# A change to a kernel

A Trainium2 kernel in Tile. Each change is traced through the code before it is run; then its result is given, and at the end why.

## The inputs

From the reference program:

~~~python
kernel_name = 'mk_adj_resnorm_d2_adj_128_c4e846'
def setup_inputs(seed: int = 0):
    np.random.seed(seed)
    _w = jnp.asarray
    def _rec_inputs():
        import jax
        import jax.numpy as jnp
        _gk = jax.random.key(seed)
        x = -0.0003929 + 0.9999 * jax.random.normal(jax.random.fold_in(_gk, 1), (16, 1024, 128), jnp.float32)
        _a = jax.random.bernoulli(jax.random.fold_in(_gk, 2), 0.015625, (1024, 1024))
        _a = jnp.logical_or(_a, jnp.swapaxes(_a, -1, -2))
        _a = jnp.logical_or(_a, jnp.eye(1024, dtype=bool))
        _af = _a.astype(jnp.float32)
        _af = _af * jax.random.uniform(jax.random.fold_in(_gk, 3), (1024, 1024), jnp.float32, 0.05, 0.00012207)
        adj = _af
        return x, adj
    x, adj = _rec_inputs()
    def _L0_gnn_setup():
        import jax, jax.numpy as jnp
        import numpy as np
        key = jax.random.key(seed)
        k1, k2, k3, k4 = jax.random.split(key, 4)
        B, N, F_in, F_out = (16, 8192, 128, 128)
        x = jax.random.normal(k1, (B, N, F_in), dtype=jnp.float32)
        adj = jax.random.uniform(k2, (N, N), dtype=jnp.float32) / N
        stdv = 1.0 / np.sqrt(F_in)
        weight = jax.random.uniform(k3, (F_in, F_out), dtype=jnp.float32, minval=-stdv, maxval=stdv)
        bias = jax.random.uniform(k4, (F_out,), dtype=jnp.float32, minval=-stdv, maxval=stdv)
        return {'x': x, 'adj': adj, 'weight': weight, 'bias': bias}
    _L0_gnn_all = _L0_gnn_setup()
    _L0_gnn_in = {k: v for k, v in _L0_gnn_all.items() if k in ('weight', 'bias', )}
    del _L0_gnn_all
    def _L1_gnn_setup():
        import jax, jax.numpy as jnp
        import numpy as np
        B, N, D = (32, 1024, 128)
        TIME_STEP = 5
        key = jax.random.key(seed)
        ks = jax.random.split(key, 12)
        s2 = 1.0 / np.sqrt(2 * D)
        s1 = 1.0 / np.sqrt(D)
        return {'input': jax.random.normal(ks[0], (B, N, D), jnp.float32), 'in_matrix': jax.random.uniform(ks[1], (N, N), jnp.float32), 'out_matrix': jax.random.uniform(ks[2], (N, N), jnp.float32), 'w3_w': jax.random.normal(ks[3], (D, 2 * D), jnp.float32) * s2, 'w3_b': jnp.zeros((D,), jnp.float32), 'u3_w': jax.random.normal(ks[4], (D, D), jnp.float32) * s1, 'u3_b': jnp.zeros((D,), jnp.float32), 'w4_w': jax.random.normal(ks[5], (D, 2 * D), jnp.float32) * s2, 'w4_b': jnp.zeros((D,), jnp.float32), 'w5_w': jax.random.normal(ks[6], (D, 2 * D), jnp.float32) * s2, 'w5_b': jnp.zeros((D,), jnp.float32), 'u5_w': jax.random.normal(ks[7], (D, D), jnp.float32) * s1, 'u5_b': jnp.zeros((D,), jnp.float32), 'time_step': TIME_STEP}
    _L1_gnn_all = _L1_gnn_setup()
    _L1_gnn_in = {k: v for k, v in _L1_gnn_all.items() if k in ('w3_w', 'w3_b', 'u3_w', 'u3_b', 'w4_w', 'w4_b', 'w5_w', 'w5_b', 'u5_w', 'u5_b', )}
    del _L1_gnn_all
    return {
        "x": x,
        "adj": adj,
        "L0_gnn_weight": _L0_gnn_in["weight"],
        "L0_gnn_bias": _L0_gnn_in["bias"],
        "L1_gnn_w3_w": _L1_gnn_in["w3_w"],
        "L1_gnn_w3_b": _L1_gnn_in["w3_b"],
        "L1_gnn_u3_w": _L1_gnn_in["u3_w"],
        "L1_gnn_u3_b": _L1_gnn_in["u3_b"],
        "L1_gnn_w4_w": _L1_gnn_in["w4_w"],
        "L1_gnn_w4_b": _L1_gnn_in["w4_b"],
        "L1_gnn_w5_w": _L1_gnn_in["w5_w"],
        "L1_gnn_w5_b": _L1_gnn_in["w5_b"],
        "L1_gnn_u5_w": _L1_gnn_in["u5_w"],
        "L1_gnn_u5_b": _L1_gnn_in["u5_b"],
    }
~~~

## The kernel

This version passes the check below.

~~~python
from contextlib import ExitStack
import concourse.bass as bass
import concourse.tile as tile
from concourse import mybir
from concourse.bass import ts
from concourse.masks import make_identity
from concourse._compat import with_exitstack
F32 = mybir.dt.float32
AF = mybir.ActivationFunctionType
ALU = mybir.AluOpType
EPS = 1e-5
STEPS = 5
QUAD = 4
@with_exitstack
def kernel_body(
    ctx: ExitStack,
    tc: tile.TileContext,
    x: bass.AP,
    adj: bass.AP,
    w0: bass.AP,
    b0: bass.AP,
    w3_w: bass.AP,
    w3_b: bass.AP,
    u3_w: bass.AP,
    u3_b: bass.AP,
    w4_w: bass.AP,
    w4_b: bass.AP,
    w5_w: bass.AP,
    w5_b: bass.AP,
    u5_w: bass.AP,
    u5_b: bass.AP,
    out: bass.AP,
):
    nc = tc.nc
    B, N, D = x.shape
    P = 128
    C = N // P
    HALF = N // 2
    QT = N // 4
    CH = C // 2
    assert D == P and N == 1024 and B % QUAD == 0
    NQ = B // QUAD
    PSUM = bass.MemoryType.PSUM
    const = ctx.enter_context(tc.tile_pool(name="const", bufs=1))
    work = ctx.enter_context(tc.tile_pool(name="work", bufs=1))
    dram = ctx.enter_context(tc.tile_pool(name="dram", bufs=1, space=bass.MemoryType.DRAM))
    ps_m = ctx.enter_context(tc.tile_pool(name="ps_m", bufs=1, space=PSUM))
    ps_g = ctx.enter_context(tc.tile_pool(name="ps_g", bufs=3, space=PSUM))
    rows = const.tile([P, QUAD, C, D], F32, name="rows")
    hid = const.tile([P, QUAD, N], F32, name="hid")
    agg = const.tile([P, QUAD, N], F32, name="agg")
    tsum = const.tile([P, 4, 2, CH, D], F32, name="tsum")
    first = const.tile([P, 2, N], F32, name="first")
    hvs = const.tile([P, 2, HALF], F32, name="hvs")
    inner = [const.tile([P, 4, 2, 2, D], F32, name=f"inner{i}") for i in range(2)]
    ypad = [const.tile([P, C, D], F32, name=f"ypad{i}") for i in range(2)]
    z_of = [tsum[:, i].rearrange("p k c d -> p (k c d)") for i in (1, 0)]
    rh_of = [tsum[:, i].rearrange("p k c d -> p (k c d)") for i in (2, 3)]
    hid_rows = hid.rearrange("p b (c d) -> p b c d", c=C)
    saved = dram.tile([B, P, N], F32, name="saved")
    seeded = [ps_m.tile([P, HALF], F32, name=f"seeded{i}") for i in range(2)]
    pb = ps_m.tile([P, HALF], F32, name="pb")
    def bank(name):
        return ps_g.tile([P, HALF], F32, tag="g", name=name)
    def as_rows(b, src):
        return src[b].rearrange("(p c) d -> p c d", c=C)
    def load(q, dst, src_of, ks=range(QUAD)):
        for k in ks:
            nc.sync.dma_start(dst[:, k], src_of(q * QUAD + k))
    def x_rows(b):
        return as_rows(b, x)
    def saved_rows(b):
        return saved[b].rearrange("p (c d) -> p c d", c=C)
    adj_rows = adj.rearrange("(p c) m -> c p m", c=C)
    raws = [agg[:, c] if c < CH else hid[:, c - CH] for c in range(C)]
    for c in range(CH):
        (nc.sync if c % 2 == 0 else nc.scalar).dma_start(raws[c], adj_rows[c])
    load(0, rows, x_rows, (0, 1))
    for c in range(CH, C):
        (nc.sync if c % 2 == 0 else nc.scalar).dma_start(raws[c], adj_rows[c])
    load(0, rows, x_rows, (2, 3))
    ident = const.tile([P, P], F32, name="ident")
    make_identity(nc, ident)
    blk = [const.tile([P, 2, CH, HALF], F32, name=f"a{i}") for i in range(2)]
    s1 = const.tile([P, CH, HALF], F32, name="s1")
    s2 = const.tile([P, CH, HALF], F32, name="s2")
    s4 = const.tile([P, CH, HALF], F32, name="s4")
    outer = {
        1: blk[0][:, 0], 2: blk[0][:, 1], 3: s4, 4: blk[1][:, 1], 5: s1, 6: s2, 7: blk[1][:, 0],
    }
    e12 = const.tile([P, 2, 4, 2, QT], F32, name="e12")
    extra = {n: const.tile([P, 3, 2, QT], F32, name=f"e{n}") for n in range(3, 8)}
    extra.update({1: e12[:, 0], 2: e12[:, 1]})
    def quarter(n, i, j):
        return outer[n][:, 2 * j : 2 * j + 2, ts(i, QT)]
    left = {}
    for n in outer:
        e = extra[n]
        left[n] = {
            1: quarter(n, 0, 0), 2: quarter(n, 0, 1), 3: e[:, 2], 4: quarter(n, 1, 1),
            5: e[:, 0], 6: e[:, 1], 7: e[:, 3] if n < 3 else quarter(n, 1, 0),
        }
    def left_sums(a11, a12, a21, a22, s1, s2, s3, s4):
        nc.vector.tensor_add(s1, a21, a22)
        nc.vector.tensor_sub(s2, s1, a11)
        nc.vector.tensor_sub(s4, a12, s2)
        nc.vector.tensor_sub(s3, a11, a21)
    def inner_left(n):
        lt = left[n]
        left_sums(lt[1], lt[2], quarter(n, 1, 0), lt[4], lt[5], lt[6], lt[7], lt[3])
    def inner_left_12():
        a = [[blk[0][:, :, 2 * j : 2 * j + 2, ts(i, QT)] for j in range(2)] for i in range(2)]
        left_sums(*a[0], *a[1], e12[:, :, 0], e12[:, :, 1], e12[:, :, 3], e12[:, :, 2])
    def turn_adj(c):
        cols = raws[c].rearrange("p (q k) -> p k q", k=C)
        i, at = divmod(c, CH)
        for j in range(2):
            pt = bank(f"pt_adj_{c}_{j}")
            pt3 = pt.rearrange("p (k q) -> p k q", k=CH)
            for k in range(CH):
                nc.tensor.transpose(pt3[:, k, :], cols[:, j * CH + k, :], ident)
            dst = blk[i][:, j, :, ts(at, P)]
            if j == 0 and i == 0:
                nc.vector.tensor_copy(dst, pt3)
            else:
                nc.scalar.copy(dst, pt3)
    for t in (pb, *seeded):
        for k in range(CH):
            nc.tensor.matmul(t[:, ts(k, P)], ident, ident, start=(k == 0), stop=True,
                             skip_group_check=True)
    for c in range(CH):
        turn_adj(c)
    inner_left_12()
    w0_sb = const.tile([P, D], F32, name="w0_sb")
    b0_bc = const.tile([P, D], F32, name="b0_bc")
    bias = const.tile([P, 8], F32, name="bias")
    bz = const.tile([P, 1], F32, name="bz")
    br = const.tile([P, 1], F32, name="br")
    bh = const.tile([P, 1], F32, name="bh")
    power = const.tile([P, C], F32, name="power")
    nc.vector.memset(power, -0.5)
    w_t = {n: const.tile([P, D], F32, name=f"{n}_t") for n in ("w3", "w4", "w5", "u3", "u5")}
    def layer0_weights():
        nc.scalar.dma_start(w0_sb, w0)
        nc.scalar.dma_start(
            b0_bc, bass.AP(tensor=b0.tensor, offset=b0.offset, ap=[[0, P], [1, D]])
        )
    def layer1_weights():
        for j, v in enumerate((w3_b, w4_b, w5_b, u3_b, u5_b)):
            nc.scalar.dma_start(bias[:, j : j + 1], v[:, None])
        nc.vector.tensor_add(bz, bias[:, 0:1], bias[:, 3:4])
        nc.vector.tensor_add(br, bias[:, 1:2], bias[:, 3:4])
        nc.vector.tensor_add(bh, bias[:, 2:3], bias[:, 4:5])
        for n, (name, w) in enumerate(
            (("w3", w3_w), ("w4", w4_w), ("w5", w5_w), ("u3", u3_w), ("u5", u5_w))
        ):
            raw = hvs[:, n % 2]
            nc.scalar.dma_start(raw[:, : w.shape[1]], w)
            if w.shape[1] == 2 * D:
                nc.vector.tensor_add(raw[:, :D], raw[:, :D], raw[:, D : 2 * D])
            pt = bank(f"pt_{name}")
            nc.tensor.transpose(pt[:, :P], raw[:, :D], ident)
            nc.vector.tensor_copy(w_t[name], pt[:, :P])
    def layernorm(y, tag):
        stats = work.tile([P, C, 6], F32, tag="stats", bufs=2, name=f"stats_{tag}")
        mv = work.tile([P, C, 2], F32, tag="mv", bufs=2, name=f"mv_{tag}")
        for c in range(C):
            nc.vector.bn_stats(stats[:, c, :], y[:, c, :])
            nc.vector.bn_aggr(mv[:, c, :], stats[:, c, :])
        rstd = work.tile([P, C], F32, tag="rstd", bufs=2, name=f"rstd_{tag}")
        nc.vector.tensor_scalar(rstd, mv[:, :, 1], EPS, None, ALU.add)
        nc.gpsimd.tensor_tensor(rstd, rstd, power, ALU.pow)
        shift = work.tile([P, C], F32, tag="shift", bufs=2, name=f"shift_{tag}")
        nc.vector.scalar_tensor_tensor(shift, mv[:, :, 0], -1.0, rstd, ALU.mult, ALU.mult)
        for c in range(C):
            nc.scalar.activation(
                y[:, c, :], y[:, c, :], AF.Identity,
                bias=shift[:, c : c + 1], scale=rstd[:, c : c + 1],
            )
    def inner_sums(xs, dst):
        nc.vector.tensor_sub(dst[0], xs(0, 1), xs(0, 0))
        nc.vector.tensor_sub(dst[1], xs(1, 1), dst[0])
        nc.vector.tensor_sub(dst[2], xs(1, 1), xs(0, 1))
        nc.vector.tensor_sub(dst[3], xs(1, 0), dst[1])
    def blocks_of(src, ns):
        halves = src.rearrange("p b (h j c) d -> p b h j c d", h=2, j=2)
        if ns == (1, 2):
            return lambda j, k: halves[:, k, :, j]
        if ns == (3,):
            return lambda j, k: halves[:, 2 + k, 1:2, j]
        at = {(6, 7): slice(1, 3), (5, 4): slice(0, 4, 3)}[ns]
        return lambda j, k: tsum[:, at, k, 2 * j : 2 * j + 2]
    def sums_of(src, ns):
        t = inner[0 if ns in ((1, 2), (6, 7)) else 1]
        inner_sums(blocks_of(src, ns), [t[:, i, : len(ns)] for i in range(4)])
    def outer_sums(src):
        lo, hi = src[:, 0:2], src[:, 2:4]
        nc.vector.tensor_sub(tsum[:, 0], hi[:, :, :CH], lo[:, :, :CH])
        nc.vector.tensor_sub(tsum[:, 1], hi[:, :, CH:], tsum[:, 0])
        nc.vector.tensor_sub(tsum[:, 2], hi[:, :, CH:], hi[:, :, :CH])
        nc.vector.tensor_sub(tsum[:, 3], lo[:, :, CH:], tsum[:, 1])
    def chain(tag, src, ns, results, hooks, order=(1, 5, 6, 2, 7, 3, 4)):
        xs = blocks_of(src, ns)
        t = inner[0 if ns in ((1, 2), (6, 7)) else 1]
        w = len(ns) * QT
        right = {
            1: xs(0, 0), 2: xs(1, 0), 3: xs(1, 1), 4: t[:, 3], 5: t[:, 0], 6: t[:, 1], 7: t[:, 2],
        }
        def flat(t):
            return t[:, :w].rearrange("p (o q) -> p o q", o=len(ns))
        pa = ps_m.tile([P, HALF], F32, tag="a", name=f"pa_{tag}")
        pc = ps_m.tile([P, HALF], F32, tag="c", name=f"pc_{tag}")
        fa, fb, fc = flat(pa), flat(pb), flat(pc)
        x11, x12, x21, x22 = results(0, 0), results(0, 1), results(1, 0), results(1, 1)
        after = {
            1: lambda: nc.scalar.copy(fb, fa),
            5: lambda: nc.scalar.copy(x22, fc),
            6: lambda: nc.scalar.copy(x12, fb),
            2: lambda: nc.scalar.copy(x11, fa),
            7: lambda: nc.vector.tensor_add(x22, fb, x22),
            3: lambda: nc.vector.tensor_add(x12, fc, x12),
            4: lambda: nc.scalar.copy(x21, fb),
        }
        bank_of = {1: pa, 2: pa, 5: pc, 3: pc, 6: pb, 7: pb, 4: pb}
        for a in order:
            for hook in hooks.get(a, ()):
                hook()
            for o, n in enumerate(ns):
                for c in range(2):
                    nc.tensor.matmul(
                        bank_of[a][:, ts(o, QT)], right[a][:, o, c, :], left[n][a][:, c, :],
                        start=(a in (1, 5) and o == 0 and c == 0), stop=(c == 1),
                        skip_group_check=True,
                    )
            after[a]()
        for hook in hooks.get("end", ()):
            hook()
    def aggregate(tag, src, hooks):
        c12 = agg[:, 2:4, :HALF]
        room = src.rearrange("p b c d -> p b (c d)")
        def two(t):
            return t.rearrange("p (k n) -> p k n", k=2)
        def into(t):
            v = t.rearrange("p o (k i n) -> p o k i n", k=2, i=2)
            return lambda i, k: v[:, :, k, i]
        chain(f"12_{tag}", src, (1, 2), into(first), hooks.get(12, {}))
        sums_of(src, (6, 7))
        nc.vector.tensor_add(agg[:, 0:2, :HALF], two(first[:, 0]), two(first[:, 1]))
        chain(
            f"3_{tag}", src, (3,), lambda i, k: agg[:, 2 + k : 3 + k, ts(i, QT)], hooks.get(3, {}),
        )
        sums_of(src, (5, 4))
        p6, p7, p5, p4 = (room[:, k] for k in range(4))
        chain(f"67_{tag}", src, (6, 7), into(room[:, 0:2]), hooks.get(67, {}))
        nc.vector.tensor_add(p6, p6, first[:, 0])
        nc.vector.tensor_add(p7, p7, p6)
        nc.vector.tensor_add(c12, c12, two(p6))
        chain(
            f"54_{tag}", src, (5, 4), into(room[:, 2:4]), hooks.get(54, {}),
            order=(1, 5, 6, 2, 7, 4, 3),
        )
        for dst, a, b in ((0, p7, p4), (1, p7, p4), (2, p7, p5), (3, p7, p5)):
            cols = ts(dst % 2, HALF)
            nc.vector.tensor_add(agg[:, dst, HALF:], a[:, cols], b[:, cols])
            if dst >= 2:
                nc.vector.tensor_add(agg[:, dst, :HALF], agg[:, dst, :HALF], p5[:, cols])
    def project(q, k, y):
        b = q * QUAD + k
        for h in range(2):
            po = seeded[h]
            po3 = po.rearrange("p (k d) -> p k d", k=CH)
            nc.scalar.copy(po3, b0_bc[:, None, :].broadcast_to([P, CH, D]))
            for c in range(CH):
                nc.tensor.matmul(
                    po3[:, c, :], agg[:, k, ts(h * CH + c, P)], w0_sb, start=False, stop=True,
                    skip_group_check=True,
                )
            nc.vector.tensor_add(y[:, ts(h, CH), :], po3, y[:, ts(h, CH), :])
        layernorm(y, f"0_{b}")
        nc.sync.dma_start(saved_rows(b), y)
    def gate_half(tag, k, h):
        z, rh = z_of[k % 2], rh_of[k % 2]
        cols = ts(h, HALF)
        pu = bank(f"pu_{tag}_{k}_{h}")
        pz = seeded[h]
        nc.tensor.matmul(
            pu, w_t["u3"], hid[:, k, cols], start=True, stop=True, skip_group_check=True
        )
        nc.scalar.copy(pz, pu)
        nc.tensor.matmul(
            pu, w_t["w4"], agg[:, k, cols], start=False, stop=True, skip_group_check=True
        )
        nc.scalar.activation(rh[:, cols], pu, AF.Sigmoid, bias=br)
        nc.vector.tensor_mul(rh[:, cols], rh[:, cols], hid[:, k, cols])
        nc.tensor.matmul(
            pz, w_t["w3"], agg[:, k, cols], start=False, stop=True, skip_group_check=True
        )
        nc.scalar.activation(z[:, cols], pz, AF.Sigmoid, bias=bz)
    def gates(tag, k):
        for h in range(2):
            gate_half(tag, k, h)
    def update(tag, k):
        z, rh = z_of[k % 2], rh_of[k % 2]
        for h in range(2):
            cols = ts(h, HALF)
            ph = bank(f"ph_{tag}_{k}_{h}")
            nc.tensor.matmul(ph, w_t["w5"], agg[:, k, cols], start=True, stop=False)
            nc.tensor.matmul(ph, w_t["u5"], rh[:, cols], start=False, stop=True)
            hv = hvs[:, h]
            nc.scalar.activation(hv, ph, AF.Tanh, bias=bh)
            nc.vector.tensor_sub(hv, hv, hid[:, k, cols])
            nc.vector.tensor_mul(hv, hv, z[:, cols])
            nc.vector.tensor_add(hid[:, k, cols], hid[:, k, cols], hv)
    def turn(name, src):
        pt = bank(name)
        pt3 = pt.rearrange("p (k q) -> p k q", k=CH)
        for c in range(CH):
            nc.tensor.transpose(pt3[:, c, :], src(c), ident)
        return pt3
    def back_to_rows(tag, k):
        for h in range(2):
            pt = turn(f"pt_{tag}_{k}_{h}", lambda c: hid[:, k, ts(h * CH + c, P)])
            nc.scalar.copy(rows[:, k, ts(h, CH), :], pt)
    def to_hidden(q, k):
        for h in range(2):
            pt = turn(f"pt0_{q}_{k}_{h}", lambda c: rows[:, k, h * CH + c, :])
            nc.scalar.copy(hid[:, k, ts(h, HALF)], pt.rearrange("p k q -> p (k q)"))
    def finish(q, k):
        b = q * QUAD + k
        y = ypad[k % 2]
        nc.sync.dma_start(y, saved_rows(b))
        for h in range(2):
            pt = turn(f"pt1_{b}_{h}", lambda c: hid[:, k, ts(h * CH + c, P)])
            nc.vector.tensor_add(y[:, ts(h, CH), :], pt, y[:, ts(h, CH), :])
        layernorm(y, f"1_{b}")
        nc.sync.dma_start(as_rows(b, out), y)
    def call(f, *args):
        return lambda: f(*args)
    def projections(q):
        room = rooms[q % 2]
        ys = [ypad[0], ypad[1], room[:, 0], room[:, 1]]
        for k in (2, 3):
            nc.sync.dma_start(ys[k], x_rows(q * QUAD + k))
        return {a: [call(project, q, k, ys[k])] for k, a in enumerate((5, 2, 3, "end"))}
    rooms = [rows, hid_rows]
    sums_of(rows, (1, 2))
    def rest_of_left():
        for c in range(CH, C):
            turn_adj(c)
        left_sums(outer[1], outer[2], outer[7], outer[4], s1, s2, outer[7], s4)
        inner_left(3)
        sums_of(rows, (3,))
        outer_sums(rows)
        inner_left(6)
        inner_left(7)
        layer0_weights()
    for q in range(NQ):
        room = rooms[q % 2]
        hooks = {}
        if q == 0:
            hooks[12] = {2: [rest_of_left]}
            hooks[67] = {1: [call(inner_left, 5), call(inner_left, 4)]}
        else:
            sums_of(room, (1, 2))
            sums_of(room, (3,))
            outer_sums(room)
            hooks[12] = projections(q - 1)
        if q == 1:
            hooks[67] = {2: [layer1_weights]}
        def fetch(q=q):
            for k in range(2):
                nc.sync.dma_start(ypad[k], x_rows(q * QUAD + k))
            if q + 1 < NQ:
                load(q + 1, rooms[(q + 1) % 2], x_rows)
            else:
                load(0, rows, saved_rows)
        hooks.setdefault(67, {})[7] = [fetch]
        aggregate(f"x{q}", room, hooks)
    for q in range(NQ):
        for s in range(STEPS):
            tag = f"{q}_{s}"
            if s == 0:
                if q > 0:
                    load(q, rows, saved_rows)
                sums_of(rows, (1, 2))
                sums_of(rows, (3,))
                outer_sums(rows)
                if q == 0:
                    hooks = {12: projections(NQ - 1)}
                else:
                    hooks = {12: {
                        a: [call(finish, q - 1, k)] for k, a in ((1, 5), (2, 2), (3, 3))
                    }}
                hooks[3] = {6: [call(to_hidden, q, 0)], 7: [call(to_hidden, q, 1)]}
                hooks[67] = {6: [call(to_hidden, q, 2)], 7: [call(to_hidden, q, 3)]}
                hooks[54] = {}
            else:
                def rest(tag=tag):
                    back_to_rows(tag, 3)
                    sums_of(rows, (3,))
                    outer_sums(rows)
                hooks = {12: {6: [call(back_to_rows, tag, 2)], 7: [rest]}, 54: {}}
            hooks[54][4] = [call(gate_half, tag, 0, 0)]
            aggregate(tag, rows, hooks)
            last = s == STEPS - 1
            back = finish if last else back_to_rows
            at = q if last else f"{q}_{s + 1}"
            gate_half(tag, 0, 1)
            gates(tag, 1)
            update(tag, 0)
            gates(tag, 2)
            update(tag, 1)
            back(at, 0)
            gates(tag, 3)
            update(tag, 2)
            if not last:
                back(at, 1)
                sums_of(rows, (1, 2))
            update(tag, 3)
    for k in (1, 2, 3):
        finish(NQ - 1, k)
_INS = [
    "x", "adj", "L0_gnn_weight", "L0_gnn_bias",
    "L1_gnn_w3_w", "L1_gnn_w3_b", "L1_gnn_u3_w", "L1_gnn_u3_b", "L1_gnn_w4_w", "L1_gnn_w4_b",
    "L1_gnn_w5_w", "L1_gnn_w5_b", "L1_gnn_u5_w", "L1_gnn_u5_b",
]
_OUTS = [((16, 1024, 128), "float32")]
def kernel(**inputs):
    import numpy as _np
    import concourse.bacc as _bacc
    import concourse.tile as _tile
    from concourse import mybir as _mybir
    from concourse.bass_utils import run_bass_kernel_spmd as _run
    nc = _bacc.Bacc("TRN2", target_bir_lowering=False, num_devices=1)
    arrays, args = {}, []
    for name in _INS:
        a = _np.ascontiguousarray(inputs[name])
        arrays[f"in_{name}_dram"] = a
        args.append(nc.dram_tensor(f"in_{name}_dram", a.shape, _mybir.dt.from_np(a.dtype), kind="ExternalInput").ap())
    for i, (shape, dtype) in enumerate(_OUTS):
        dt = _mybir.dt.from_np(_np.dtype(dtype))
        args.append(nc.dram_tensor(f"out_{i}_dram", shape, dt, kind="ExternalOutput").ap())
    with _tile.TileContext(nc) as tc:
        kernel_body(tc, *args)
    r = _run(nc, [arrays], core_ids=[0])
    got = tuple(r.results[0][f"out_{i}_dram"] for i in range(len(_OUTS)))
    return got[0]
~~~

## The check

Each version is built for the chip and then run in the instruction-level simulator with its race detector on. The run must end, and the outputs must be finite and agree with the reference within bounds. A version can fail by a data race, a semaphore race, a deadlock, NaN or inf, wrong values, a read of memory that it has not written, or a refusal by the build. The simulator fills memory that was never written with NaN and refuses most reads of bytes that still belong to an earlier tile. Tile gives a tile its slot at its first write; tiles of one tag take their slots in the order in which the code first writes them, while other ready work may be reordered; a deadlock over slots is found when the kernel is built. The race detector takes semaphore waits and drains, with what follows from them, as order. Queue order serves between TensorE's matmuls and transposes, except in the row-tile case below; on another engine it does not order a compute instruction's write after an earlier compute instruction's read, whatever the distance. It also counts as data races, when nothing orders them, two engines on one PSUM bank and 32-partition quadrant, reads included; two matmuls from different row tiles of one tiling mode into one bank and quadrant; and two Pool instructions in which different Q7 cores both read or both write the same 16 partitions, the cores being counted from each operand's start partition. A wait on an engine's compute instruction covers its earlier compute instructions. Most reads of SBUF or PSUM bytes last written under another tensor's name are refused, padding included.

## Change 1, to the kernel above

~~~diff
--- before.py
+++ after.py
@@ -141,42 +141,49 @@
     nc.vector.memset(power, -0.5)
     w_t = {n: const.tile([P, D], F32, name=f"{n}_t") for n in ("w3", "w4", "w5", "u3", "u5")}
     def layer0_weights():
-        nc.scalar.dma_start(w0_sb, w0)
-        nc.scalar.dma_start(
-            b0_bc, bass.AP(tensor=b0.tensor, offset=b0.offset, ap=[[0, P], [1, D]])
-        )
+        nc.sync.dma_start(w0_sb, w0)
+        nc.sync.dma_start(b0_bc, bass.AP(tensor=b0.tensor, offset=b0.offset, ap=[[0, P], [1, D]]))
+    raw_of = {
+        "w3": (w3_w, hvs[:, 0, : 2 * D]), "w4": (w4_w, hvs[:, 0, 2 * D :]),
+        "w5": (w5_w, hvs[:, 1, : 2 * D]), "u3": (u3_w, hvs[:, 1, 2 * D : 3 * D]),
+        "u5": (u5_w, hvs[:, 1, 3 * D :]),
+    }
+    def load_layer1_weights():
+        for j, v in enumerate((w3_b, w4_b, w5_b, u3_b, u5_b)):
+            nc.sync.dma_start(bias[:, j : j + 1], v[:, None])
+        for w, raw in raw_of.values():
+            nc.sync.dma_start(raw, w)
     def layer1_weights():
-        for j, v in enumerate((w3_b, w4_b, w5_b, u3_b, u5_b)):
-            nc.scalar.dma_start(bias[:, j : j + 1], v[:, None])
-        nc.vector.tensor_add(bz, bias[:, 0:1], bias[:, 3:4])
+        tc.keep_in_program_order(nc.vector.tensor_add(bz, bias[:, 0:1], bias[:, 3:4]))
         nc.vector.tensor_add(br, bias[:, 1:2], bias[:, 3:4])
         nc.vector.tensor_add(bh, bias[:, 2:3], bias[:, 4:5])
-        for n, (name, w) in enumerate(
-            (("w3", w3_w), ("w4", w4_w), ("w5", w5_w), ("u3", u3_w), ("u5", u5_w))
-        ):
-            raw = hvs[:, n % 2]
-            nc.scalar.dma_start(raw[:, : w.shape[1]], w)
+        for name, (w, raw) in raw_of.items():
             if w.shape[1] == 2 * D:
-                nc.vector.tensor_add(raw[:, :D], raw[:, :D], raw[:, D : 2 * D])
+                tc.keep_in_program_order(
+                    nc.vector.tensor_add(raw[:, :D], raw[:, :D], raw[:, D : 2 * D])
+                )
             pt = bank(f"pt_{name}")
-            nc.tensor.transpose(pt[:, :P], raw[:, :D], ident)
+            tc.keep_in_program_order(nc.tensor.transpose(pt[:, :P], raw[:, :D], ident))
             nc.vector.tensor_copy(w_t[name], pt[:, :P])
-    def layernorm(y, tag):
-        stats = work.tile([P, C, 6], F32, tag="stats", bufs=2, name=f"stats_{tag}")
-        mv = work.tile([P, C, 2], F32, tag="mv", bufs=2, name=f"mv_{tag}")
-        for c in range(C):
+    def layernorm(y, tag, store):
+        n = y.shape[1]
+        stats = work.tile([P, n, 6], F32, tag=f"stats{n}", bufs=2, name=f"stats_{tag}")
+        mv = work.tile([P, n, 2], F32, tag=f"mv{n}", bufs=2, name=f"mv_{tag}")
+        for c in range(n):
             nc.vector.bn_stats(stats[:, c, :], y[:, c, :])
             nc.vector.bn_aggr(mv[:, c, :], stats[:, c, :])
-        rstd = work.tile([P, C], F32, tag="rstd", bufs=2, name=f"rstd_{tag}")
-        nc.vector.tensor_scalar(rstd, mv[:, :, 1], EPS, None, ALU.add)
-        nc.gpsimd.tensor_tensor(rstd, rstd, power, ALU.pow)
-        shift = work.tile([P, C], F32, tag="shift", bufs=2, name=f"shift_{tag}")
-        nc.vector.scalar_tensor_tensor(shift, mv[:, :, 0], -1.0, rstd, ALU.mult, ALU.mult)
-        for c in range(C):
+        rstd = work.tile([P, n], F32, tag=f"rstd{n}", bufs=2, name=f"rstd_{tag}")
+        shift = work.tile([P, n], F32, tag=f"shift{n}", bufs=2, name=f"shift_{tag}")
+        nc.gpsimd.tensor_scalar(rstd, mv[:, :, 1], EPS, None, ALU.add)
+        nc.gpsimd.tensor_tensor(rstd, rstd, power[:, :n], ALU.pow)
+        nc.gpsimd.tensor_tensor(shift, mv[:, :, 0], rstd, ALU.mult)
+        nc.gpsimd.tensor_scalar(shift, shift, -1.0, None, ALU.mult)
+        for c in range(n):
             nc.scalar.activation(
                 y[:, c, :], y[:, c, :], AF.Identity,
                 bias=shift[:, c : c + 1], scale=rstd[:, c : c + 1],
             )
+        nc.sync.dma_start(store, y)
     def inner_sums(xs, dst):
         nc.vector.tensor_sub(dst[0], xs(0, 1), xs(0, 0))
         nc.vector.tensor_sub(dst[1], xs(1, 1), dst[0])
@@ -193,12 +200,14 @@
     def sums_of(src, ns):
         t = inner[0 if ns in ((1, 2), (6, 7)) else 1]
         inner_sums(blocks_of(src, ns), [t[:, i, : len(ns)] for i in range(4)])
-    def outer_sums(src):
+    def outer_sums(src, early=True, late=True):
         lo, hi = src[:, 0:2], src[:, 2:4]
-        nc.vector.tensor_sub(tsum[:, 0], hi[:, :, :CH], lo[:, :, :CH])
-        nc.vector.tensor_sub(tsum[:, 1], hi[:, :, CH:], tsum[:, 0])
-        nc.vector.tensor_sub(tsum[:, 2], hi[:, :, CH:], hi[:, :, :CH])
-        nc.vector.tensor_sub(tsum[:, 3], lo[:, :, CH:], tsum[:, 1])
+        if early:
+            nc.vector.tensor_sub(tsum[:, 2], hi[:, :, CH:], hi[:, :, :CH])
+            nc.vector.tensor_add(tsum[:, 1], tsum[:, 2], lo[:, :, :CH])
+        if late:
+            nc.vector.tensor_sub(tsum[:, 0], hi[:, :, :CH], lo[:, :, :CH])
+            nc.vector.tensor_sub(tsum[:, 3], lo[:, :, CH:], tsum[:, 1])
     def chain(tag, src, ns, results, hooks, order=(1, 5, 6, 2, 7, 3, 4)):
         xs = blocks_of(src, ns)
         t = inner[0 if ns in ((1, 2), (6, 7)) else 1]
@@ -232,7 +241,8 @@
                         start=(a in (1, 5) and o == 0 and c == 0), stop=(c == 1),
                         skip_group_check=True,
                     )
-            after[a]()
+            with tc.high_priority():
+                after[a]()
         for hook in hooks.get("end", ()):
             hook()
     def aggregate(tag, src, hooks):
@@ -269,15 +279,16 @@
         for h in range(2):
             po = seeded[h]
             po3 = po.rearrange("p (k d) -> p k d", k=CH)
-            nc.scalar.copy(po3, b0_bc[:, None, :].broadcast_to([P, CH, D]))
+            with tc.high_priority():
+                nc.scalar.copy(po3, b0_bc[:, None, :].broadcast_to([P, CH, D]))
             for c in range(CH):
                 nc.tensor.matmul(
                     po3[:, c, :], agg[:, k, ts(h * CH + c, P)], w0_sb, start=False, stop=True,
                     skip_group_check=True,
                 )
-            nc.vector.tensor_add(y[:, ts(h, CH), :], po3, y[:, ts(h, CH), :])
-        layernorm(y, f"0_{b}")
-        nc.sync.dma_start(saved_rows(b), y)
+            with tc.high_priority():
+                nc.vector.tensor_add(y[:, ts(h, CH), :], po3, y[:, ts(h, CH), :])
+        layernorm(y, f"0_{b}", saved_rows(b))
     def gate_half(tag, k, h):
         z, rh = z_of[k % 2], rh_of[k % 2]
         cols = ts(h, HALF)
@@ -325,15 +336,18 @@
         for h in range(2):
             pt = turn(f"pt0_{q}_{k}_{h}", lambda c: rows[:, k, h * CH + c, :])
             nc.scalar.copy(hid[:, k, ts(h, HALF)], pt.rearrange("p k q -> p (k q)"))
-    def finish(q, k):
+    def finish(q, k, y, halves=False):
         b = q * QUAD + k
-        y = ypad[k % 2]
-        nc.sync.dma_start(y, saved_rows(b))
-        for h in range(2):
+        dst = as_rows(b, out)
+        for h in range(2):
+            part = y[:, ts(h, CH), :]
             pt = turn(f"pt1_{b}_{h}", lambda c: hid[:, k, ts(h * CH + c, P)])
-            nc.vector.tensor_add(y[:, ts(h, CH), :], pt, y[:, ts(h, CH), :])
-        layernorm(y, f"1_{b}")
-        nc.sync.dma_start(as_rows(b, out), y)
+            with tc.high_priority():
+                nc.vector.tensor_add(part, pt, part)
+            if halves:
+                layernorm(part, f"1_{b}_{h}", dst[:, ts(h, CH), :])
+        if not halves:
+            layernorm(y, f"1_{b}", dst)
     def call(f, *args):
         return lambda: f(*args)
     def projections(q):
@@ -343,30 +357,27 @@
             nc.sync.dma_start(ys[k], x_rows(q * QUAD + k))
         return {a: [call(project, q, k, ys[k])] for k, a in enumerate((5, 2, 3, "end"))}
     rooms = [rows, hid_rows]
-    sums_of(rows, (1, 2))
-    def rest_of_left():
+    def turn_rest():
         for c in range(CH, C):
             turn_adj(c)
+    def outer_left():
         left_sums(outer[1], outer[2], outer[7], outer[4], s1, s2, outer[7], s4)
         inner_left(3)
-        sums_of(rows, (3,))
-        outer_sums(rows)
-        inner_left(6)
-        inner_left(7)
-        layer0_weights()
     for q in range(NQ):
         room = rooms[q % 2]
         hooks = {}
         if q == 0:
-            hooks[12] = {2: [rest_of_left]}
+            hooks[12] = {
+                5: [turn_rest],
+                6: [outer_left, call(sums_of, rows, (3,))],
+                7: [call(outer_sums, rows), call(inner_left, 6), call(inner_left, 7)],
+            }
             hooks[67] = {1: [call(inner_left, 5), call(inner_left, 4)]}
+            layer0_weights()
+            sums_of(rows, (1, 2))
         else:
-            sums_of(room, (1, 2))
-            sums_of(room, (3,))
-            outer_sums(room)
             hooks[12] = projections(q - 1)
-        if q == 1:
-            hooks[67] = {2: [layer1_weights]}
+            hooks[12][6] = [call(sums_of, room, (3,)), call(outer_sums, room, False, True)]
         def fetch(q=q):
             for k in range(2):
                 nc.sync.dma_start(ypad[k], x_rows(q * QUAD + k))
@@ -374,26 +385,38 @@
                 load(q + 1, rooms[(q + 1) % 2], x_rows)
             else:
                 load(0, rows, saved_rows)
+            if q == 0:
+                load_layer1_weights()
+        def ahead(room):
+            sums_of(room, (1, 2))
+            outer_sums(room, True, False)
         hooks.setdefault(67, {})[7] = [fetch]
+        hooks[54] = {2: [call(ahead, rooms[(q + 1) % 2])]}
+        if q == 1:
+            hooks[54][7] = [layer1_weights]
         aggregate(f"x{q}", room, hooks)
+    y_of = [ypad[0], ypad[1], hvs.rearrange("p h (c d) -> p (h c) d", c=CH), ypad[0]]
+    def finish_early(q, k):
+        nc.sync.dma_start(y_of[k], saved_rows(q * QUAD + k))
+        finish(q, k, y_of[k])
     for q in range(NQ):
         for s in range(STEPS):
             tag = f"{q}_{s}"
             if s == 0:
-                if q > 0:
+                hooks = {54: {}}
+                if q == 0:
+                    hooks[12] = projections(NQ - 1)
+                    hooks[12][6] = [call(sums_of, rows, (3,)), call(outer_sums, rows, False, True)]
+                else:
                     load(q, rows, saved_rows)
-                sums_of(rows, (1, 2))
-                sums_of(rows, (3,))
-                outer_sums(rows)
-                if q == 0:
-                    hooks = {12: projections(NQ - 1)}
-                else:
-                    hooks = {12: {
-                        a: [call(finish, q - 1, k)] for k, a in ((1, 5), (2, 2), (3, 3))
-                    }}
+                    sums_of(rows, (1, 2))
+                    sums_of(rows, (3,))
+                    outer_sums(rows)
+                    hooks[12] = {
+                        a: [call(finish_early, q - 1, k)] for k, a in ((1, 5), (2, 2), (3, 3))
+                    }
                 hooks[3] = {6: [call(to_hidden, q, 0)], 7: [call(to_hidden, q, 1)]}
                 hooks[67] = {6: [call(to_hidden, q, 2)], 7: [call(to_hidden, q, 3)]}
-                hooks[54] = {}
             else:
                 def rest(tag=tag):
                     back_to_rows(tag, 3)
@@ -402,23 +425,33 @@
                 hooks = {12: {6: [call(back_to_rows, tag, 2)], 7: [rest]}, 54: {}}
             hooks[54][4] = [call(gate_half, tag, 0, 0)]
             aggregate(tag, rows, hooks)
+            at = f"{q}_{s + 1}"
             last = s == STEPS - 1
-            back = finish if last else back_to_rows
-            at = q if last else f"{q}_{s + 1}"
+            end = last and q == NQ - 1
+            if end:
+                load(q, rows, saved_rows)
             gate_half(tag, 0, 1)
             gates(tag, 1)
             update(tag, 0)
             gates(tag, 2)
             update(tag, 1)
-            back(at, 0)
+            if end:
+                finish(q, 0, rows[:, 0])
+            elif last:
+                finish_early(q, 0)
+            else:
+                back_to_rows(at, 0)
             gates(tag, 3)
             update(tag, 2)
-            if not last:
-                back(at, 1)
+            if end:
+                finish(q, 1, rows[:, 1])
+            elif not last:
+                back_to_rows(at, 1)
                 sums_of(rows, (1, 2))
             update(tag, 3)
-    for k in (1, 2, 3):
-        finish(NQ - 1, k)
+            if end:
+                finish(q, 2, rows[:, 2])
+                finish(q, 3, rows[:, 3], halves=True)
 _INS = [
     "x", "adj", "L0_gnn_weight", "L0_gnn_bias",
     "L1_gnn_w3_w", "L1_gnn_w3_b", "L1_gnn_u3_w", "L1_gnn_u3_b", "L1_gnn_w4_w", "L1_gnn_w4_b",
~~~

### Trace

1. The diff, hunk by hunk.
- `layer0_weights`: its DMAs move to `nc.sync`. `raw_of` places five weights in `hvs`, and `load_layer1_weights` fills them and `bias`.
- `layer1_weights` only computes, with `tc.keep_in_program_order` on some instructions.
- `layernorm` takes `store`, sizes its tiles by `n`, adds tags `stats{n}` and others, and moves small arithmetic to Pool.
- `outer_sums` splits into early (`tsum` 2, 1) and late (`tsum` 0, 3).
- `after[a]()` and parts of `project` and `finish` go under `tc.high_priority()`.
- `finish` takes `y` and an option for halves.
- First loop: hooks move, and `ahead` and the weight loads are added.
- Second loop: `y_of` with `hvs` as a third buffer, and an ending that uses `rows`.

2. Weight staging. `hvs` is [128, 2, 512]. The slices are row 0 0:256 (w3), row 0 256:512 (w4), row 1 0:256 (w5), row 1 256:384 (u3) and row 1 384:512 (u5). The shapes match [128,256] and [128,128], and no slice overlaps another. They are written in `fetch` at q=0 and read at q=1 in `hooks[54][7]`. Does anything else touch `hvs` between? `update` and `y_of[2]` occur only in the second loop, so the staging stays intact. `w0_sb` and `b0_bc` are loaded before the q=0 aggregate, and `project` first runs at q=1. The `w_t` tiles are written at q=1, before the first `gate_half`.

3. `keep_in_program_order` wraps the add, the in-place adds and the transposes. Could pinning make a cycle? The operands come from DMAs written earlier in the code, and each `bank` tile is first written in code order. A pin to code order agrees with both, so no edge points backwards. The method's own definition is not printed, so its existence is taken from the call alone.

4. `layernorm`. Pool computes `rstd = var + EPS`, then `pow` with `power[:, :n]`, then `shift = mean * rstd`, then times -1. This equals the former `(mean * -1) * rstd`. All four operands are SBUF fp32, so the rule that GpSimd has no PSUM access is not touched. Does the Trainium skill's warning on consecutive Pool instructions bite? It concerns a different core's partitions; here every operand starts at partition 0, so core k reads what core k wrote. Tile supplies the waits for DVE to Pool and Pool to ACT. `store` follows the activations on the same `y`.

5. Space, since little is left. Bytes per partition: `rows`, `hid`, `agg`, `tsum` 65536; `first` 8192; `hvs` 4096; `inner` 16384; `ypad` 8192; `ident` 512; `blk` 32768; `s1`, `s2`, `s4` 24576; `e12` 16384; five `extra` tiles of 6144, 30720; `w0_sb` and `b0_bc` 1024; `w_t` 2560. The sum is 210944. `bias`, `power`, `bz`, `br`, `bh` at 32 each give 160, so 211104. The n=8 work tiles take 384+128+64+64 = 640, so 211744. The new n=4 tags take 192+64+64+64 = 384, giving 212128. The usable space, about 208 KiB, is about 212,800, so about 700 bytes remain. It fits, closely. PSUM remains 2 seeded + pb + a + c + 3 g = 8 banks.

6. `outer_sums`. Old `tsum1 = hi2 - (hi1 - lo1)`; new `tsum1 = (hi2 - hi1) + lo1`, the same value up to rounding. `tsum3 = lo2 - tsum1` needs `tsum1` from the early part, which is written one aggregate before.

7. Does `ahead` overwrite live operands? It runs at a=2 of chain 54. That chain reads `slice(0, 4, 3)`, which is `tsum` 0 and 3, and `inner[1]`. `ahead` writes `inner[0]` and `tsum` 2 and 1, last read by chain 67, earlier in the code. The late part writes `tsum` 0 and 3 at a=6 of the next chain 12, after chain 54. `sums_of(room, (3,))` writes `inner[1]` there, while chain 12 reads `inner[0]`. The disjoint halves hold.

8. Is the next room loaded when `ahead` reads it? q=0: `fetch` at 67/7 loads x 4..7 into `hid_rows`, whose raw adjacency was consumed by `turn_rest` in chain 12. q=1: x 8..11 go into `rows`, after `projections(0)` used `rows[:,0:2]` in chain 12. q=3: `load(0, rows, saved_rows)` reads saved 0..3, stored during q=1. `rooms[4 % 2]` is `rows`. In the second loop, q=0 s=0 then runs (3,) and the late part only, which complete the set. At s>=1, `rest` still computes all four.

9. q=0 hooks. Chain 12 uses `left[1]` and `left[2]`, from `blk[0]` and `e12`, both ready. `turn_rest` at 5 fills `blk[1]`; `outer_left` at 6 reads outer 1, 2, 7, 4 and writes `s1`, `s2`, `s4` and outer 7; `inner_left(3)` precedes chain 3. Hook 7 runs `outer_sums`, `inner_left(6)` and `inner_left(7)`, needed only after chain 12. Raws in `agg` are consumed before this: c<4 before the loop. `agg` is first written after chain 12, and that closes the order.
`projections` uses keys 5, 2, 3 and "end", so key 6 overwrites nothing. `hooks[54][7]` is set after `hooks[54]` is created.

10. High priority. Could a copy overtake a matmul it depends on? `after[1]` reads `pa` and writes `pb`; dependencies are tracked through tile access and priority chooses only among ready work. None of the raised instructions is the first write of a rotating tile: the targets are `pb`, `first`, `agg`, the room, `seeded` and `y`. The slot order of tags a, c and g is thus unchanged. The bank `start` flags are unchanged too: `pb` and `seeded` keep bits set by the opening identity matmuls, so `start=False` adds onto the copied value.

11. `finish`. For q<3 at s=4, k=0 uses `ypad[0]`; the next group's hooks take k=1 in `ypad[1]`, k=2 in `hvs`, k=3 in `ypad[0]`. `hvs.rearrange("p h (c d) -> p (h c) d")` merges stride 512 = 4*128 with stride 128, a valid [128, 8, 128] view. All `update` calls of the former group come earlier in code, and later ones must wait for the store that reads `hvs`. `hid[:,1..3]` is read by hooks in chain 12, while `to_hidden` writes from chain 3 on.

12. End, q=3 s=4. `load(3, rows, saved_rows)` comes after `aggregate`, whose last reads of `p7`, `p5`, `p4` lie in `rows`; Tile orders the overwrite after them. `finish` 0 follows `update` 0, `finish` 1 follows `update` 2, and 2 and 3 follow `update` 3. No `back_to_rows` runs to disturb `rows`. For k=3 each half has n=4, `power[:, :4]`, and a store to `dst[:, ts(h, CH), :]`; each c row is normalised over its own 128 values, so halving changes nothing. All 16 batches are stored exactly once: 0..11 through `finish_early`, 12..15 here.

13. Weighing. The riskiest new access is `ahead` writing `tsum` 1 and 2 and `inner[0]` under chain 54, closed by `slice(0, 4, 3)` and the `inner` choice in `chain`. The remaining doubts are the space margin of about 700 bytes and the scheduler under priorities, and neither shows a fault. The forecast is that the version passes.

Verdict before the run: it passes the check (chance of passing: 86 in 100).

### Result

The version passed the check. It also gave the right result on a Trainium2 chip.

## Why change 1 passed

A near version read memory that it had not written, or went out of bounds:

~~~text
RuntimeError: Attempt to read data for sbuf tensor inner0_75 (id: 12) accessed memory that's uninitialized
~~~

From that version to this one:

~~~diff
--- before.py
+++ after.py
@@ -375,4 +375,5 @@
             hooks[67] = {1: [call(inner_left, 5), call(inner_left, 4)]}
             layer0_weights()
+            sums_of(rows, (1, 2))
         else:
             hooks[12] = projections(q - 1)
~~~

The easiest place to break is the first use of `inner[0]`. In the first loop, `chain` for `(1, 2)` takes `right` operands 4, 5, 6 and 7 from `t[:, 3]`, `t[:, 0]`, `t[:, 1]` and `t[:, 2]`, where `t` is `inner[0]`.

For q of 1 to 3, `ahead` fills it during the previous aggregate: `hooks[54] = {2: [call(ahead, rooms[(q + 1) % 2])]}`. The q=0 aggregate has no predecessor. Its `hooks[12]` calls `sums_of` only for `(3,)`, which writes `inner[1]`, and the `(6, 7)` sums follow chain 12. The line that keeps this right is `sums_of(rows, (1, 2))` in the `q == 0` branch. It writes all four `inner[0]` sums for both products before `aggregate`. Its source `rows` was loaded before the loop.

The near version differs by exactly that line. Its message names `inner0_75` as uninitialized, which fits `name=f"inner{i}"` with i=0. The message does not name the reader. It is likely the order-5 matmul, the first in `order=(1, 5, 6, 2, 7, 3, 4)` to use `t`. The deciding rule, from the stated check, is that bytes must be written before they are read.

The trace in hindsight. Steps 7 and 8 tracked `ahead` for later groups, but no step closed the first `inner[0]` access. Step 9 checked only the left operands: "Chain 12 uses `left[1]` and `left[2]`". Step 13 named `ahead` as riskiest, not the q=0 line. So the pass was forecast without closing the risk that the near run exposes. Step 5's total recounts to 212128 bytes, leaving about 700 of about 212,800. Step 3 rested on the unprinted definition of `keep_in_program_order`; the result settles that this version builds. It also settles the space doubt and the priority doubt for this build. The chip run separately gave the right result.

To carry over. When a loop's preparatory write moves into the previous iteration, check the first trip separately: find the line that writes each operand, right as well as left, before its first matmul.
